# A change to a kernel

A Trainium2 kernel in Tile. Each change is traced through the code before it is run; then its result is given, and at the end why.

## The inputs

The reference program's inputs, by name, type and shape:

~~~text
x: float32 [64, 32, 256]
itok_B_1_198: int32 [64]
itok_B_0_7: int32 [64]
itok_B_0_6: int32 [64]
itok_B_0_15: int32 [64]
L0_cond_weights: float32 [200, 32, 32]
L0_attn_Wq: float32 [2048, 256]
L0_attn_Wk: float32 [2048, 256]
L0_attn_Wv: float32 [2048, 256]
L0_attn_Wg: float32 [2048, 256]
L0_attn_Wo: float32 [256, 2048]
L0_attn_Ws1: float32 [16, 256]
L0_attn_Ws2: float32 [1024, 16]
L0_attn_bs2: float32 [1024]
L0_attn_g_norm_weight: float32 [128]
L0_cond2_Wg: float32 [256, 1024]
L0_cond2_Wu: float32 [256, 1024]
L0_cond2_Wd: float32 [1024, 256]
L0_cond2_Ag: float32 [8, 256, 16]
L0_cond2_Bg: float32 [8, 16, 1024]
L0_cond2_Au: float32 [8, 256, 16]
L0_cond2_Bu: float32 [8, 16, 1024]
L0_cond2_Ad: float32 [8, 1024, 16]
L0_cond2_Bd: float32 [8, 16, 256]
L0_ffn_w1: float32 [682, 256]
L0_ffn_w3: float32 [682, 256]
L0_ffn_w2: float32 [256, 682]
L1_cond_W: float32 [256, 256]
L1_cond_A: float32 [8, 16, 256]
L1_cond_Bm: float32 [8, 256, 16]
L1_cond_scalings: float32 [8]
L1_attn_W_qkv: float32 [256, 768]
L1_attn_b_qkv: float32 [768]
L1_attn_W_dense: float32 [256, 256]
L1_attn_b_dense: float32 [256]
L1_cond2_W: float32 [16, 256, 256]
L1_cond2_b: float32 [16, 256]
L1_ffn_w_gate_up: float32 [1408, 256]
L1_ffn_w_down: float32 [256, 704]
~~~

## The kernel

This version passes the check below. Parts that the changes do not touch are left out, as marked.

~~~python
from contextlib import ExitStack
import numpy as np
import concourse.bass as bass
import concourse.tile as tile
from concourse import mybir
from concourse._compat import with_exitstack
F32 = mybir.dt.float32
I32 = mybir.dt.int32
AF = mybir.ActivationFunctionType
ALU = mybir.AluOpType
AX = mybir.AxisListType
P = 128
B = 64
T = 32
D = 256
NG = 16
# ... lines 17 to 34 left out
    same = p[:, None] // T == p[None, :] // T
# ... lines 36 to 69 left out
):
    nc = tc.nc
    MULT, ADD, SUB, MAX, MIN = ALU.mult, ALU.add, ALU.subtract, ALU.max, ALU.min
    keep = ctx.enter_context(tc.tile_pool(name="keep", bufs=1))
    psum = ctx.enter_context(tc.tile_pool(name="psum", bufs=8, space=bass.MemoryType.PSUM))
    def bank():
        return psum.tile([P, 512], F32, tag="ps", name="ps")
# ... lines 77 to 80 left out
    def const(name):
        lo, hi = _CONST[name]
        return ct[:, lo:hi]
    ident = const("ident")
    xq = []
    for q in range(8):
        t = keep.tile([P, 2, D], F32, tag=f"x{q}", name=f"x{q}")
# ... lines 88 to 90 left out
        xq.append(t)
    xg = [xq[g // 2][:, g % 2, :] for g in range(NG)]
# ... lines 93 to 102 left out
    def idx(name, of=itf):
        lo, hi = _IDX[name]
        return of[:, lo:hi]
    cidx = keep.tile([P, NG], I32, tag="cidx", name="cidx")
    nc.vector.tensor_scalar(cidx, idx("cond_tok"), 32.0, const("p_mod32"), MULT, ADD)
    eidx = keep.tile([P, B], I32, tag="eidx", name="eidx")
    nc.vector.tensor_scalar(eidx, idx("expert"), 128.0, const("p"), MULT, ADD)
    m7 = keep.tile([P, B], F32, tag="m7", name="m7")
    nc.vector.tensor_scalar(m7, idx("lora"), const("adapter"), None, ALU.is_equal)
    m6 = keep.tile([P, B], F32, tag="m6", name="m6")
    nc.vector.tensor_scalar(m6, idx("lora2"), const("adapter"), scal, ALU.is_equal, MULT)
    slots = ctx.enter_context(tc.tile_pool(name="slots", bufs=10))
    def slot(name, shape):
        return slots.tile(shape, F32, tag="slot", name=name)
    kept = ctx.enter_context(tc.tile_pool(name="kept", bufs=1))
    f1 = kept.tile([P, 2, 768], F32, tag="f1", name="f1")
    f3 = kept.tile([P, 2, 768], F32, tag="f3", name="f3")
    f2w = kept.tile([P, 6, D], F32, tag="f2w", name="f2w")
    f13 = kept.tile([P, 2, P], F32, tag="f13", name="f13")
    guT = kept.tile([P, 2, 1408], F32, tag="guT", name="guT")
    dnT = kept.tile([P, 6, D], F32, tag="dnT", name="dnT")
    def largest(s, r, v):
        nc.vector.tensor_reduce(s, v, AX.X, MAX, apply_absolute_value=True)
        nc.vector.tensor_scalar(s, s, 1.0 / 127.0, 1e-8, MULT, MAX)
        nc.vector.reciprocal(r, s)
    def rounded(v, s, r):
        nc.vector.tensor_scalar(v, v, r, ROUND, MULT, ADD)
        nc.vector.tensor_scalar(v, v, ROUND, 127.0, SUB, MIN)
        nc.vector.tensor_scalar(v, v, -127.0, s, MAX, MULT)
    def prepare(pool):
        for t, src in ((f1, f1T), (f3, f3T), (f2w, f2T)):
            nc.scalar.dma_start(out=t, in_=src.rearrange("(c p) f -> p c f", p=P))
        nc.gpsimd.memset(dnT[:64, 5, :], 0.0)
        rows = [(wgu[k * P : (k + 1) * P, :], D) for k in range(11)]
        rows += [(wdown[k * P : (k + 1) * P, :], 704) for k in range(2)]
        tiles = {}
# ... lines 139 to 145 stand in the diff
            flat = t.rearrange("p c f -> p (c f)")
            part = pool.tile([P, 1], F32, tag="part", name="part")
            yield
            nc.vector.tensor_reduce(part, flat, AX.X, ADD, apply_absolute_value=True)
            yield
            ps = bank()
            nc.tensor.matmul(ps[:, :1], lhsT=ones, rhs=part, start=True, stop=True)
            s = pool.tile([P, 1], F32, tag="tsc", name="tsc")
            nc.vector.tensor_scalar(s, ps[:, :1], 1.0 / (682 * 256), None, MULT)
            r = pool.tile([P, 1], F32, tag="trc", name="trc")
            nc.vector.reciprocal(r, s)
            for lo in (0, 768):
                v = flat[:, lo : lo + 768]
                yield
                nc.vector.tensor_scalar(v, v, r, ROUND, MULT, ADD)
                nc.vector.tensor_scalar(v, v, ROUND, 1.0, SUB, MIN)
                yield
                nc.vector.tensor_scalar(v, v, -1.0, s, MAX, MULT)
        for i, t in enumerate((f1, f3)):
            nc.gpsimd.tensor_copy(f13[:, :, i * 64 : (i + 1) * 64], t[:, :, 640:704])
        load_row(0)
        load_row(1)
        for k, (_, n) in enumerate(rows):
# ... lines 169 to 171 left out
            yield
            largest(s, r, t)
            rounded(t, s, r)
            yield
            if k < 11:
                ps = bank()
                for c in range(2):
                    nc.tensor.transpose(ps[:, c * P : (c + 1) * P], t[:, c * P : (c + 1) * P], ident)
                nc.scalar.copy(
                    guT[:, :, k * P : (k + 1) * P], ps[:, :D].rearrange("p (c f) -> p c f", c=2)
                )
            else:
                cols = slice((k - 11) * P, (k - 10) * P)
                ps, p5 = bank(), bank()
                for c in range(4):
                    nc.tensor.transpose(ps[:, c * P : (c + 1) * P], t[:, c * P : (c + 1) * P], ident)
                nc.tensor.transpose(p5[:, :P], t[:, 512:640], ident)
                nc.tensor.transpose(p5[:, P : 2 * P], t[:, 576:704], ident)
                nc.scalar.copy(dnT[:, 0:4, cols], ps.rearrange("p (c f) -> p c f", c=4))
# ... lines 191 to 196 stand in the diff
        preparing = prepare(s1.enter_context(tc.tile_pool(name="rows", bufs=2)))
        weights = {}
        def load_weights(hq):
            got = []
            for name, src in (("wq", wqT), ("wk", wkT), ("wv", wvT), ("wg", wgT)):
                t = slot(name, [P, 2, 512])
                cols = slice(hq * 512, (hq + 1) * 512)
                if name in ("wv", "wg"):
                    nc.sync.dma_start(out=t, in_=src[:, cols].rearrange("(c p) f -> p c f", p=P))
                else:
                    for c in range(2):
                        halves = src[c * P : (c + 1) * P, cols].rearrange(
                            "p (h half r) -> p half h r", h=4, half=2
                        )
                        for half in range(2):
                            nc.sync.dma_start(
                                out=t[:, c, half * 256 : (half + 1) * 256].rearrange(
                                    "p (h r) -> p h r", h=4
                                ),
                                in_=halves[:, half, :, :],
                            )
                got.append(t)
            t = slot("wo", [P, 4, D])
# ... lines 220 to 223 left out
        def scale_wo(hq):
            t = weights[hq][4]
            nc.vector.tensor_scalar(t, t, gnwt, None, MULT)
        ws1c = p1.tile([P, 2, 16], F32, tag="ws1c", name="ws1c")
        nc.sync.dma_start(out=ws1c, in_=ws1T.rearrange("(c p) r -> p c r", p=P))
        ws1 = p1.tile([P, 2, 4, 32], F32, tag="ws1", name="ws1")
        nc.vector.memset(ws1, 0.0)
        for i in range(4):
            nc.vector.tensor_copy(ws1[:, :, i, :16], ws1c)
        ws2 = p1.tile([P, 1024], F32, tag="ws2", name="ws2")
        for i in range(4):
            nc.sync.dma_start(out=ws2[32 * i : 32 * i + 17, :], in_=ws2T)
# ... lines 236 to 249 stand in the diff
                w4 = work.tile([P, 4, T], F32, tag="w4", name="w4")
                nc.vector.tensor_tensor(
                    w4,
                    cwt[:, g, :].unsqueeze(1).to_broadcast([P, 4, T]),
                    const("blk4").unsqueeze(2).to_broadcast([P, 4, T]),
                    MULT,
                )
                for c in range(2):
                    nc.tensor.matmul(
                        banks[c][:, gi * P : (gi + 1) * P],
                        lhsT=xg[g][:, c * P : (c + 1) * P],
                        rhs=w4.rearrange("p a b -> p (a b)"),
# ... lines 262 to 280 stand in the diff
        state = [{} for _ in steps]
        def at(i):
            hq, q = steps[i]
            return hq, q, weights[hq], hsT[q // 2], (q % 2) * 256, state[i]
        def project_qk(i, which, pr):
            hq, q, w, hs, lo, s = at(i)
            wt = w[0 if which == "q" else 1]
            ps = bank()
            for half in range(2):
                for c in range(2):
                    nc.tensor.matmul(
                        ps[:, half * 256 : (half + 1) * 256],
                        lhsT=wt[:, c, half * 256 + pr * P : half * 256 + (pr + 1) * P],
# ... lines 294 to 299 left out
            nc.vector.tensor_tensor(by_t(a.rearrange("p h t -> p (h t)")), by_t(ps), cosb, MULT)
            nc.vector.tensor_tensor(by_t(b.rearrange("p h t -> p (h t)")), by_t(ps), sinb, MULT)
            t = work.tile([P, 2, 256], F32, tag=f"{which}T", name=f"{which}T", bufs=2)
            nc.gpsimd.tensor_tensor(t[:, 0, :], a[:, 0, :], b[:, 1, :], SUB)
            nc.gpsimd.tensor_tensor(t[:, 1, :], a[:, 1, :], b[:, 0, :], ADD)
            s[which, pr] = t
        def by_parity(ap):
            return ap.rearrange("p (r e d) -> p r e d", r=2, e=2)
        def project_vg(i, which):
            hq, q, w, hs, lo, s = at(i)
            wt = w[2 if which == "v" else 3]
            for gi in range(2):
                ps = bank()
                for c in range(2):
                    nc.tensor.matmul(
# ... lines 315 to 321 stand in the diff
                    to, of = by_parity(t), by_parity(ps)
                    nc.scalar.activation(to[:, :, 0, :], of[:, :, 0, :], AF.Silu)
                    for half in range(2):
                        here, there = slice(half * 64, half * 64 + 64), slice(64 - half * 64, P - half * 64)
                        nc.scalar.activation(to[here, :, 1, :], of[there, :, 1, :], AF.Silu)
                s[which, gi] = t
# ... lines 328 to 339 stand in the diff
                        c0 = hq * 256 + i * P
                        l, m = ws2[rows, c0 : c0 + P], r[rows, lo : lo + 256]
                    nc.tensor.matmul(
                        banks[i][:, major * 256 : (major + 1) * 256], lhsT=l, rhs=m, start=True, stop=True
                    )
            for i in range(2):
                nc.scalar.activation(es[:, i::2, :], banks[i].rearrange("p (k m) -> p k m", k=2), AF.Exp)
            flat = es.rearrange("p k m -> p (k m)")
            nc.vector.tensor_scalar(flat, flat, E32, 1.0 / E32, MIN, MAX)
            s["es"] = es
        def quarters(product):
            for e in range(2):
                for at in range(2):
                    out = at ^ e
                    product(e, slice(64 * at, 64 * at + 64), slice(64 * out, 64 * out + 64))
        def cumsum(i):
            s = state[i]
            banks = [bank(), bank()]
            for gi in range(2):
                def product(e, rows, out):
                    nc.tensor.matmul(
                        banks[e][out, gi * P : (gi + 1) * P].rearrange("p (r m) -> p r m", r=2),
                        lhsT=const("pair")[rows, :],
                        rhs=by_parity(s["es"][:, gi, :])[rows, :, e, :], start=True, stop=True,
# ... lines 364 to 366 left out
            for e in range(2):
                nc.vector.reciprocal(t[:, e, :], banks[e][:, :256])
            s["enz"] = t
        def scores(i):
            s = state[i]
            banks = [bank(), bank()]
            for gi in range(2):
                for pr in range(2):
                    k = gi * 2 + pr
                    for half in range(2):
                        for e in range(2):
                            r = slice(64 * e, 64 * e + 64)
                            for bp in range(2):
                                tok = slice(gi * P + bp * 64, gi * P + bp * 64 + 64)
                                nc.tensor.matmul(
                                    banks[e][64 * bp : 64 * bp + 64, k * 64 : (k + 1) * 64],
                                    lhsT=s["k", pr][r, half, tok], rhs=s["q", pr][r, half, tok],
                                    start=(half == 0), stop=(half == 1),
                                )
            aT = work.tile([P, 2, 4, 64], F32, tag="aT", name="aT", bufs=1)
            for e in range(2):
                nc.vector.tensor_tensor(
                    aT[:, e, :, :], banks[e][:, :256].rearrange("p (k t) -> p k t", k=4),
                    const("pair_scaled").unsqueeze(1).to_broadcast([P, 4, 64]), MULT,
                )
            s["aT"] = aT
        def attend(i):
            s = state[i]
            banks = [bank(), bank()]
            for k in range(4):
                gi, pr = k // 2, k % 2
                def product(e, rows, out):
                    h = pr * 2 + e
                    nc.tensor.matmul(
                        banks[e][out, k * 64 : (k + 1) * 64], lhsT=s["aT"][rows, e, k, :],
                        rhs=s["es"][rows, gi, h * 64 : (h + 1) * 64], start=True, stop=True,
                    )
                quarters(product)
            ok = work.tile([P, 8, 64], F32, tag="ok", name="ok", bufs=1)
# ... lines 406 to 441 left out
        def mix(i):
            s = state[i]
            banks = [bank(), bank()]
# ... lines 445 to 463 left out
        def values(i):
# ... lines 465 to 467 left out
            po = [bank(), bank()]
            s["po"] = po
            for k in range(4):
                gi, pr = k // 2, k % 2
                def product(e, rows, out):
                    h = pr * 2 + e
                    nc.tensor.matmul(
                        po[e][out, k * P : (k + 1) * P], lhsT=s["w2T"][rows, e, k, :],
                        rhs=s["v", gi][rows, h * P : (h + 1) * P], start=True, stop=True,
                    )
                quarters(product)
            for e in range(2):
                for k in range(4):
                    sq = work.tile([P, P], F32, tag="sq", name="sq", bufs=1)
# ... lines 482 to 485 left out
        def norm(i):
            s = state[i]
            nc.vector.scalar_tensor_tensor(s["f"], s["f"], 1.0 / P, s["e2"], MULT, ADD)
# ... lines 489 to 491 left out
        def gate(i):
# ... lines 493 to 496 left out
            for e in range(2):
                for k in range(4):
                    gi, h = k // 2, k % 2 * 2 + e
                    nc.vector.scalar_tensor_tensor(
                        s["og", gi][:, h, :], s["po"][e][:, k * P : (k + 1) * P],
                        f2[:, e * 4 + k : e * 4 + k + 1], s["g", gi][:, h * P : (h + 1) * P], MULT, MULT,
                    )
        def turn_og(i):
            s = state[i]
            for gi in range(2):
                ps = bank()
                for h in range(4):
                    nc.tensor.transpose(ps[:, h * P : (h + 1) * P], s["og", gi][:, h, :], ident)
                t = work.tile([P, 4, P], F32, tag="ogT", name="ogT")
                to = t.rearrange("p (r e) t -> p r e t", e=2)
                of = ps.rearrange("p (r e t) -> p r e t", r=2, e=2)
                nc.scalar.copy(to[:, :, 0, :], of[:, :, 0, :])
                for half in range(2):
                    here, there = slice(half * 64, half * 64 + 64), slice(64 - half * 64, P - half * 64)
                    nc.scalar.copy(to[:, :, 1, here], of[:, :, 1, there])
                s["ogT", gi] = t
        def leave(i):
            hq, q, w, hs, lo, s = at(i)
            ps = bank()
            for gi in range(2):
                for h in range(4):
                    nc.tensor.matmul(
                        ps[:, gi * D : (gi + 1) * D], lhsT=s["ogT", gi][:, h, :], rhs=w[4][:, h, :],
                        start=(h == 0), stop=(h == 3),
                    )
            xf = xq[q].rearrange("p g f -> p (g f)")
            nc.vector.tensor_tensor(xf, ps, xf, ADD)
            s.clear()
        def turn(n):
# ... lines 531 to 551 stand in the diff
            on(n, project_vg, "g")
# ... lines 553 to 562 stand in the diff
                    scale_wo(n // 8)
        for _ in preparing:
            pass
# ... lines 566 to 604 stand in the diff
    dw = load_w("dw", [P, 2, D], wdense.rearrange("(c p) f -> p c f", p=P))
# ... lines 606 to 746 stand in the diff
        for gi in range(2):
            for o in range(2):
                ps = bank()
                for k in range(2):
                    nc.tensor.matmul(
                        ps[:, :384], lhsT=c["eT"][:, k, gi * P : (gi + 1) * P],
                        rhs=qkvw[:, k, o * 384 : (o + 1) * 384], start=(k == 0), stop=(k == 1),
                    )
                def part(ap, lo, n):
                    return ap.rearrange("p (h s d) -> p s h d", s=3, d=16)[:, lo : lo + n, :, :]
                bias = qkvb[:, o * 384 : (o + 1) * 384]
                nc.vector.tensor_tensor(
                    qk[:, gi, :, o * 8 : (o + 1) * 8, :], part(ps[:, :384], 0, 2), part(bias, 0, 2), ADD
                )
                for e in range(2):
                    def of_head(ap):
                        return part(ap, 2, 1)[:, 0, :, :].rearrange("p (i e) d -> p i e d", e=2)[:, :, e, :]
                    nc.vector.tensor_tensor(
                        vb[:, gi, o * 4 : (o + 1) * 4, e, e * 16 : (e + 1) * 16],
                        of_head(ps[:, :384]), of_head(bias), ADD,
                    )
        ra = work.tile([P, 64, 4], F32, tag="ra4", name="ra4", bufs=1)
        rb = work.tile([P, 64, 4], F32, tag="rb4", name="rb4", bufs=1)
        v = qk.rearrange("p g s h d -> p (g s h) d")
        def freq(name, lo, n):
            return const(name)[:, lo : lo + n].unsqueeze(1).to_broadcast([P, 64, n])
        nc.vector.tensor_tensor(ra, v[:, :, 0:4], freq("cos4", 0, 4), MULT)
        nc.vector.tensor_tensor(rb[:, :, 0:2], v[:, :, 2:4], freq("sin4", 0, 2), MULT)
        nc.vector.tensor_tensor(rb[:, :, 2:4], v[:, :, 0:2], freq("sin4", 2, 2), MULT)
        nc.vector.tensor_tensor(v[:, :, 0:4], ra, rb, ADD)
        c["qk"] = qk
    def turn_qk(ch):
        c = chunks[ch]
        pq, pk = bank(), bank()
        flat = c["qk"].rearrange("p g s h d -> p g s (h d)")
        for which, ps in ((0, pq), (1, pk)):
            for gi in range(2):
                for o in range(2):
                    k = gi * 2 + o
                    nc.tensor.transpose(
                        ps[:, k * P : (k + 1) * P], flat[:, gi, which, o * P : (o + 1) * P], ident
                    )
        qT = work.tile([P, 4, P], F32, tag="qT2", name="qT2", bufs=1)
        nc.scalar.mul(qT.rearrange("p k t -> p (k t)"), pq, 0.25)
        kb = work.tile([P, 16, 2, T], F32, tag="kb", name="kb", bufs=1)
        nc.vector.tensor_tensor(
            kb, by_batch(pk).unsqueeze(2).to_broadcast([P, 16, 2, T]),
            const("head2").unsqueeze(1).unsqueeze(3).to_broadcast([P, 16, 2, T]), MULT,
        )
        c["qT"], c["kb"] = qT, kb
    def attn_scores(ch, k):
        c = chunks[ch]
        if k == 0:
            c["banks"] = [bank() for _ in range(4)]
        banks = c["banks"]
        for b in range(4):
            for i in range(4):
                r = slice(32 * i, 32 * i + 32)
                nc.tensor.matmul(
                    banks[i][32 * b : 32 * b + 32, k * 64 : (k + 1) * 64],
# ... lines 807 to 812 left out
        s = work.tile([P, 2, 16, T], F32, tag="sc", name="sc", bufs=1)
# ... lines 814 to 837 left out
    def attn_values(ch, k):
# ... lines 839 to 841 left out
        banks = c["banks"]
        gi, o = k // 2, k % 2
# ... lines 844 to 860 left out
        ps = bank()
        for gi in range(2):
# ... lines 863 to 871 left out
    def fetch(ch, b):
        got = experts.setdefault(ch, {})
        if b < 8:
            at, table = eidx[:, ch * 8 + b : ch * 8 + b + 1], ew
            t = work.tile([P, 2, D], F32, tag="we", name="we", bufs=8)
            to = t.rearrange("p c f -> p (c f)")
            got[b] = t
        else:
# ... lines 880 to 882 left out
            to = got[8][:, b - 8, :]
        row = work.tile([P, 1], I32, tag="at", name="at", bufs=10)
# ... lines 885 to 893 left out
    def run_experts(ch, groups=(0, 1)):
        c = chunks[ch]
        got = experts[ch]
        bias = got[8]
        ps = bank()
        for gi in groups:
# ... lines 900 to 915 left out
        largest(s[:, :n], r[:, :n], y[:, g, :] if n > 1 else y[:, groups[0], :])
        for i, gi in enumerate(groups):
            rounded(y[:, gi, :], s[:, i : i + 1], r[:, i : i + 1])
    def turn_y(ch, groups=(0, 1)):
        c = chunks[ch]
        turned(lambda gi, k: c["y"][:, gi, k * P : (k + 1) * P], "", None, None, groups, c["y3T"])
    def quant_up(ch, gi):
        c = chunks[ch]
        h = work.tile([P, 704], F32, tag="h", name="h")
        for n in range(2):
            pair = []
            for lo in (n * 352, 704 + n * 352):
                ps = bank()
# ... lines 929 to 933 left out
                pair.append(ps)
            sg = work.tile([P, 352], F32, tag="sg2", name="sg2")
            nc.scalar.activation(sg, pair[0][:, :352], AF.Silu)
            nc.vector.tensor_tensor(h[:, n * 352 : (n + 1) * 352], pair[1][:, :352], sg, MULT)
        c["h", gi] = h
    def quant_h(ch, gi):
        h = chunks[ch]["h", gi]
# ... lines 941 to 944 left out
    def turn_h(ch, gi):
        c = chunks[ch]
        if gi == 0:
            c["h3T"] = work.tile([P, 2, 6, P], F32, tag="h3T", name="h3T", bufs=1)
        h, h3T = c["h", gi], c["h3T"]
        ps, last = bank(), bank()
        for k in range(4):
            nc.tensor.transpose(ps[:, k * P : (k + 1) * P], h[:, k * P : (k + 1) * P], ident)
        for k, lo in ((0, 512), (1, 576)):
            nc.tensor.transpose(last[:, k * P : (k + 1) * P], h[:, lo : lo + P], ident)
        nc.scalar.copy(h3T[:, gi, 0:4, :], ps.rearrange("p (k t) -> p k t", k=4))
        nc.scalar.copy(h3T[:, gi, 4:6, :], last[:, :256].rearrange("p (k t) -> p k t", k=2))
    def quant_down(ch, gi):
        c = chunks[ch]
        apart = ch == 7
        if gi == 0:
            c["res"] = work.tile([P, 2, D], F32, tag="res", name="res", bufs=1)
        if gi == 0 or apart:
            c["last"] = bank()
        ps, res = c["last"], c["res"]
        for k in range(6):
            nc.tensor.matmul(
                ps[:, gi * D : (gi + 1) * D], lhsT=c["h3T"][:, gi, k, :], rhs=dnT[:, k, :],
                start=(k == 0), stop=(k == 5),
            )
        if apart:
            nc.vector.tensor_tensor(res[:, gi, :], ps[:, gi * D : (gi + 1) * D], xq[ch][:, gi, :], ADD)
            nc.sync.dma_start(out=out[ch * 256 + gi * P : ch * 256 + (gi + 1) * P, :], in_=res[:, gi, :])
        elif gi == 1:
            nc.vector.tensor_tensor(res, two(ps), xq[ch], ADD)
            nc.sync.dma_start(
                out=out[ch * 256 : (ch + 1) * 256, :].rearrange("(g p) f -> p g f", p=P), in_=res
            )
    def turn2(n):
        def on(i, f, *a):
# ... lines 980 to 1006 stand in the diff
        on(n - 2, quant_h, 0)
        on(n - 1, fetch, 3)
        on(n, down_adapters)
        on(n - 1, fetch, 4)
        if not last:
            on(n - 2, quant_up, 1)
            on(n - 2, quant_h, 1)
        on(n - 1, fetch, 5)
        on(n, down)
# ... lines 1016 to 1019 left out
        on(n, ffn_up, 0)
        on(n - 1, attn_values, 1)
        on(n, ffn_up, 1)
        on(n - 1, attn_values, 2)
        on(n, ffn_up, 2)
        on(n - 1, attn_values, 3)
        on(n, ffn_up, 3)
        on(n - 1, fetch, 6)
        on(n, ffn_up, 4)
# ... lines 1029 to 1031 left out
        on(n, ffn_up, 5)
# ... lines 1033 to 1038 left out
        on(n, ffn_down)
# ... lines 1040 to 1044 left out
        on(n, linear_in)
# ... lines 1046 to 1050 left out
        on(n, linear_adapters)
        if last:
            on(n - 1, run_experts)
        on(n + 1, tokens_in)
        on(n, linear)
    def drain():
        quant_down(5, 0)
        qkv(7)
# ... lines 1059 to 1080 left out
        quant_down(6, 1)
        run_experts(7, (0,))
        run_experts(7, (1,))
        turn_y(7, (0,))
        quant_up(7, 0)
        quant_h(7, 0)
        turn_y(7, (1,))
        quant_up(7, 1)
        quant_h(7, 1)
# ... lines 1090 to 1096 stand in the diff
        drain()
def kernel(**inputs):
    import concourse.bacc as _bacc
    from concourse.bass_utils import run_bass_kernel_spmd as _run
    a = {k: np.asarray(v) for k, v in inputs.items()}
    def per_token(i):
        return np.repeat(i.reshape(NG, 4).T, T, axis=0)
    def to_all(i):
        return np.broadcast_to(i[None, :], (P, i.shape[0]))
    idxs = np.concatenate(
# ... lines 1107 to 1110 left out
        axis=1,
    )
    def ranks(m):
        return m.transpose(1, 0, 2).reshape(m.shape[1], -1)
    def padded(m, axis):
        pad = [(0, 0), (0, 0)]
        pad[axis] = (0, 768 - m.shape[axis])
        return np.pad(m, pad)
    arrays = {
        "x": a["x"].reshape(B * T, D),
        "consts": _constants(),
        "idxs": idxs,
        "condw": a["L0_cond_weights"].reshape(200 * 32, 32),
# ... lines 1124 to 1129 left out
        "ws2T": np.concatenate([a["L0_attn_Ws2"].T, a["L0_attn_bs2"][None, :]], axis=0),
        "gnw": a["L0_attn_g_norm_weight"][:, None],
        "cg": a["L0_cond2_Wg"],
        "cu": a["L0_cond2_Wu"],
        "cd": a["L0_cond2_Wd"],
        "ag": ranks(a["L0_cond2_Ag"]),
        "bg": a["L0_cond2_Bg"].reshape(P, 1024),
        "au": ranks(a["L0_cond2_Au"]),
        "bu": a["L0_cond2_Bu"].reshape(P, 1024),
        "ad": ranks(a["L0_cond2_Ad"]),
        "bd": a["L0_cond2_Bd"].reshape(P, D),
# ... lines 1141 to 1144 left out
        "laT": a["L1_cond_A"].reshape(P, D).T,
        "lb": a["L1_cond_Bm"].transpose(0, 2, 1).reshape(P, D),
# ... lines 1147 to 1151 left out
        "ew": a["L1_cond2_W"].reshape(16 * P, 2 * D),
# ... lines 1153 to 1158 left out
    for name, v in arrays.items():
        v = np.ascontiguousarray(v)
        sent[f"in_{name}"] = v
        args.append(
            nc.dram_tensor(f"in_{name}", v.shape, mybir.dt.from_np(v.dtype), kind="ExternalInput").ap()
        )
    args.append(nc.dram_tensor("out_0", (B * T, D), F32, kind="ExternalOutput").ap())
# ... lines 1166 to 1169 left out
~~~

## The check

Each version is built for the chip and then run in the instruction-level simulator with its race detector on. The run must end, and the outputs must be finite and agree with the reference within bounds. A version can fail by a data race, a semaphore race, a deadlock, NaN or inf, wrong values, a read of memory that it has not written, or a refusal by the build. The simulator fills memory that was never written with NaN and refuses most reads of bytes that still belong to an earlier tile. Tile gives a tile its slot at its first write; tiles of one tag take their slots in the order in which the code first writes them, while other ready work may be reordered; a deadlock over slots is found when the kernel is built. The race detector takes semaphore waits and drains, with what follows from them, as order. Queue order serves between TensorE's matmuls and transposes, except in the row-tile case below; on another engine it does not order a compute instruction's write after an earlier compute instruction's read, whatever the distance. It also counts as data races, when nothing orders them, two engines on one PSUM bank and 32-partition quadrant, reads included; two matmuls from different row tiles of one tiling mode into one bank and quadrant; and two Pool instructions in which different Q7 cores both read or both write the same 16 partitions, the cores being counted from each operand's start partition. A wait on an engine's compute instruction covers its earlier compute instructions. Most reads of SBUF or PSUM bytes last written under another tensor's name are refused, padding included.

## Change 1, to the kernel above

~~~diff
--- before.py
+++ after.py
@@ -139,7 +139,7 @@
         def load_row(k):
             if k < len(rows):
                 src, n = rows[k]
-                t = pool.tile([P, n], F32, tag=f"row{n}", name=f"row{n}")
+                t = pool.tile([P, n], F32, tag=f"row{n}", name=f"row{n}", bufs=2 if n == D else 1)
                 nc.scalar.dma_start(out=t, in_=src)
                 tiles[k] = t
         for t in (f1, f3, f2w):
@@ -191,6 +191,176 @@
                 nc.scalar.copy(dnT[:, 4, cols], p5[:, :P])
                 nc.scalar.copy(dnT[64:, 5, cols], p5[64:, P : 2 * P])
             load_row(k + 2)
+    def load(to, src):
+        nc.sync.dma_start(out=to, in_=src)
+        return to
+    mlp = {}
+    def load_mlp(part):
+        if part == 0:
+            mlp["adapters"] = adapters = slot("adapters", [P, 1024])
+            agau = adapters[:, :512].rearrange("p (i c r) -> p i c r", i=2, c=2)
+            with nc.allow_non_contiguous_dma(reason="ranks of an adapter"):
+                load(agau[:, 0, :, :], ag.rearrange("(c p) r -> p c r", p=P))
+                load(agau[:, 1, :, :], au.rearrange("(c p) r -> p c r", p=P))
+            mlp["agau"] = agau
+            mlp["la"] = load(
+                adapters[:, 512:768].rearrange("p (c f) -> p c f", c=2), laT.rearrange("(c p) f -> p c f", p=P)
+            )
+            mlp["lbt"] = load(adapters[:, 768:], lb)
+        if part < 2:
+            for name, src in (("cgt", cg), ("cut", cu)):
+                mlp[name, part] = load(
+                    slot(f"{name}{part}", [P, 2, 512]),
+                    src[:, part * 512 : (part + 1) * 512].rearrange("(c p) f -> p c f", p=P),
+                )
+        if part == 0:
+            mlp["bgt"] = load(slot("bgt", [P, 1024]), bg)
+            mlp["but"] = load(slot("but", [P, 1024]), bu)
+        if part == 2:
+            mlp["adt"] = slot("adt", [P, 8, P])
+            with nc.allow_non_contiguous_dma(reason="ranks of an adapter"):
+                load(mlp["adt"], ad.rearrange("(c p) r -> p c r", p=P))
+        if part >= 2:
+            i = part - 2
+            mlp["cdt", i] = load(
+                slot(f"cdt{i}", [P, 4, D]), cd[i * 512 : (i + 1) * 512, :].rearrange("(c p) f -> p c f", p=P)
+            )
+    first = ctx.enter_context(tc.tile_pool(name="first", bufs=1))
+    chunks = [{} for _ in range(8)]
+    def two(ap):
+        return ap.rearrange("p (g f) -> p g f", g=2)
+    def turned(of, name, pool, bufs=None, groups=(0, 1), to=None):
+        ps = bank()
+        for gi in groups:
+            for c in range(2):
+                nc.tensor.transpose(
+                    ps[:, c * 256 + gi * P : c * 256 + (gi + 1) * P], of(gi, c), ident
+                )
+        t = pool.tile([P, 2, 256], F32, tag=name, name=name, bufs=bufs) if to is None else to
+        cols = slice(groups[0] * P, (groups[-1] + 1) * P)
+        nc.scalar.copy(t[:, :, cols], ps.rearrange("p (c t) -> p c t", c=2)[:, :, cols])
+        return t
+    def of_batch(m, ch):
+        return m[:, ch * 8 : ch * 8 + 8].unsqueeze(2).to_broadcast([P, 8, T])
+    def by_batch(ap):
+        return ap.rearrange("p (b t) -> p b t", t=T)
+    def tokens_in(ch):
+        c = chunks[ch]
+        c["xT"] = turned(lambda gi, k: xq[ch][:, gi, k * P : (k + 1) * P], "xT", first, 2)
+    def adapters_in(ch):
+        c = chunks[ch]
+        ps = bank()
+        for i in range(2):
+            for k in range(2):
+                nc.tensor.matmul(
+                    ps[:, i * 256 : (i + 1) * 256], lhsT=mlp["agau"][:, i, k, :], rhs=c["xT"][:, k, :],
+                    start=(k == 0), stop=(k == 1),
+                )
+        u = first.tile([P, 2, 256], F32, tag="u", name="u")
+        for i in range(2):
+            nc.vector.tensor_tensor(
+                by_batch(u[:, i, :]), by_batch(ps[:, i * 256 : (i + 1) * 256]), of_batch(m7, ch), MULT
+            )
+        c["u"] = u
+        c["hT"] = first.tile([P, 8, 256], F32, tag="hT", name="hT")
+    def gate_up(ch, k):
+        c = chunks[ch]
+        cols = slice(k * P, (k + 1) * P)
+        part = slice(k % 4 * P, (k % 4 + 1) * P)
+        ps = bank()
+        for i, (wt, bt) in enumerate(((mlp["cgt", k // 4], mlp["bgt"]), (mlp["cut", k // 4], mlp["but"]))):
+            o = ps[:, i * 256 : (i + 1) * 256]
+            for j in range(2):
+                nc.tensor.matmul(o, lhsT=wt[:, j, part], rhs=c["xT"][:, j, :], start=(j == 0), stop=False)
+            nc.tensor.matmul(o, lhsT=bt[:, cols], rhs=c["u"][:, i, :], start=False, stop=True)
+        sg = first.tile([P, 256], F32, tag="sg", name="sg", bufs=2)
+        nc.scalar.activation(sg, ps[:, :256], AF.Silu)
+        nc.vector.tensor_tensor(c["hT"][:, k, :], ps[:, 256:], sg, MULT)
+    def down_adapters(ch):
+        c = chunks[ch]
+        ps = bank()
+        for k in range(8):
+            nc.tensor.matmul(
+                ps[:, :256], lhsT=mlp["adt"][:, k, :], rhs=c["hT"][:, k, :], start=(k == 0), stop=(k == 7)
+            )
+        ud = big.tile([P, 256], F32, tag="ud", name="ud")
+        nc.vector.tensor_tensor(by_batch(ud), by_batch(ps[:, :256]), of_batch(m7, ch), MULT)
+        c["ud"] = ud
+    def down(ch):
+        c = chunks[ch]
+        ps = bank()
+        for i in range(2):
+            o = ps[:, i * 256 : (i + 1) * 256]
+            for k in range(8):
+                nc.tensor.matmul(
+                    o, lhsT=mlp["cdt", k // 4][:, k % 4, i * P : (i + 1) * P], rhs=c["hT"][:, k, :],
+                    start=(k == 0), stop=False,
+                )
+            nc.tensor.matmul(o, lhsT=bdt[:, i * P : (i + 1) * P], rhs=c["ud"], start=False, stop=True)
+        yT = big.tile([P, 2, 256], F32, tag="yT", name="yT")
+        nc.scalar.copy(yT.rearrange("p c t -> p (c t)"), ps)
+        c["yT"] = yT
+        c["gT"] = first.tile([P, 8, 256], F32, tag="hT", name="gT")
+    def ffn_up(ch, k):
+        c = chunks[ch]
+        yT, gT = c["yT"], c["gT"]
+        ps = bank()
+        sg = first.tile([P, 256], F32, tag="sg", name="sg", bufs=2)
+        if k < 5:
+            for i, wt in enumerate((f1, f3)):
+                for j in range(2):
+                    nc.tensor.matmul(
+                        ps[:, i * 256 : (i + 1) * 256], lhsT=wt[:, j, k * P : (k + 1) * P],
+                        rhs=yT[:, j, :], start=(j == 0), stop=(j == 1),
+                    )
+            nc.scalar.activation(sg, ps[:, :256], AF.Silu)
+            nc.vector.tensor_tensor(gT[:, k, :], ps[:, 256:], sg, MULT)
+        else:
+            for j in range(2):
+                nc.tensor.matmul(
+                    ps[:, :256], lhsT=f13[:, j, :], rhs=yT[:, j, :], start=(j == 0), stop=(j == 1)
+                )
+            nc.scalar.activation(sg[:64, :], ps[:64, :256], AF.Silu)
+            nc.vector.tensor_tensor(gT[:64, 5, :], ps[64:, :256], sg[:64, :], MULT)
+    def ffn_down(ch):
+        c = chunks[ch]
+        ps = bank()
+        for gi in range(2):
+            for k in range(6):
+                n = P if k < 5 else 64
+                nc.tensor.matmul(
+                    ps[:, gi * D : (gi + 1) * D], lhsT=c["gT"][:n, k, gi * P : (gi + 1) * P],
+                    rhs=f2w[:n, k, :], start=(k == 0), stop=(k == 5),
+                )
+        x = xq[ch].rearrange("p g f -> p (g f)")
+        nc.vector.tensor_tensor(x, ps, x, ADD)
+    def linear_in(ch):
+        c = chunks[ch]
+        c["xT"] = turned(lambda gi, k: xq[ch][:, gi, k * P : (k + 1) * P], "xT", first, 2)
+        nc.gpsimd.tensor_tensor(xq[ch], xq[ch], db.unsqueeze(1).to_broadcast([P, 2, D]), ADD)
+    def linear_adapters(ch):
+        c = chunks[ch]
+        ps = bank()
+        for k in range(2):
+            nc.tensor.matmul(
+                ps[:, :256], lhsT=mlp["la"][:, k, :], rhs=c["xT"][:, k, :], start=(k == 0), stop=(k == 1)
+            )
+        xa = big.tile([P, 256], F32, tag="xa", name="xa")
+        nc.vector.tensor_tensor(by_batch(xa), by_batch(ps[:, :256]), of_batch(m6, ch), MULT)
+        c["xa"] = xa
+    def linear(ch):
+        c = chunks[ch]
+        ps = bank()
+        for i in range(2):
+            o = ps[:, i * 256 : (i + 1) * 256]
+            for k in range(2):
+                nc.tensor.matmul(
+                    o, lhsT=lw[:, k, i * P : (i + 1) * P], rhs=c["xT"][:, k, :], start=(k == 0), stop=False
+                )
+            nc.tensor.matmul(o, lhsT=mlp["lbt"][:, i * P : (i + 1) * P], rhs=c["xa"], start=False, stop=True)
+        eT = big.tile([P, 2, 256], F32, tag="eT", name="eT", bufs=2)
+        nc.scalar.copy(eT.rearrange("p c t -> p (c t)"), ps)
+        c["eT"] = eT
     with ExitStack() as s1:
         p1 = s1.enter_context(tc.tile_pool(name="p1", bufs=1))
         work = s1.enter_context(tc.tile_pool(name="work", bufs=2))
@@ -236,14 +406,14 @@
         load_weights(0)
         load_weights(1)
         cwt = p1.tile([P, NG, T], F32, tag="cwt", name="cwt")
-        for g in range(NG):
-            nc.gpsimd.indirect_dma_start(
-                out=cwt[:, g, :], out_offset=None, in_=condw,
-                in_offset=bass.IndirectOffsetOnAxis(ap=cidx[:, g : g + 1], axis=0),
-            )
-        hsT = []
-        for q in range(4):
-            t = p1.tile([P, 2, 512], F32, tag=f"hsT{q}", name=f"hsT{q}")
+        def gather(q):
+            for g in range(q * 4, q * 4 + 4):
+                nc.gpsimd.indirect_dma_start(
+                    out=cwt[:, g, :], out_offset=None, in_=condw,
+                    in_offset=bass.IndirectOffsetOnAxis(ap=cidx[:, g : g + 1], axis=0),
+                )
+        hsT = [p1.tile([P, 2, 512], F32, tag=f"hsT{q}", name=f"hsT{q}") for q in range(4)]
+        def condition(q):
             banks = [bank(), bank()]
             for gi in range(4):
                 g = q * 4 + gi
@@ -262,19 +432,23 @@
                         start=True, stop=True,
                     )
             for c in range(2):
-                nc.scalar.copy(t[:, c, :], banks[c])
-            hsT.append(t)
-        rT = []
-        for q in range(4):
-            t = p1.tile([P, 512], F32, tag=f"rT{q}", name=f"rT{q}")
+                nc.scalar.copy(hsT[q][:, c, :], banks[c])
+        rT = [p1.tile([P, 512], F32, tag=f"rT{q}", name=f"rT{q}") for q in range(2)]
+        def low_rank(q):
+            half = slice(q % 2 * 64, q % 2 * 64 + 64)
             ps = bank()
             for c in range(2):
                 nc.tensor.matmul(
                     ps, lhsT=ws1[:, c, :, :].rearrange("p i r -> p (i r)"), rhs=hsT[q][:, c, :],
                     start=(c == 0), stop=(c == 1),
                 )
-            nc.scalar.activation(t, ps, AF.Identity, bias=const("row16"))
-            rT.append(t)
+            nc.scalar.activation(rT[q // 2][half, :], ps[half, :], AF.Identity, bias=const("row16")[half, :])
+        for q in range(4):
+            gather(q)
+        for q in range(4):
+            condition(q)
+        for q in range(4):
+            low_rank(q)
         cosb = const("cos").unsqueeze(1).to_broadcast([P, 16, T])
         sinb = const("sin").unsqueeze(1).to_broadcast([P, 16, T])
         steps = [(hq, q) for hq in range(4) for q in range(8)]
@@ -315,7 +489,7 @@
                         ps, lhsT=hs[:, c, lo + gi * P : lo + (gi + 1) * P], rhs=wt[:, c, :],
                         start=(c == 0), stop=(c == 1),
                     )
-                t = work.tile([P, 512], F32, tag=which, name=which, bufs=4)
+                t = work.tile([P, 512], F32, tag=which, name=which, bufs=2 if which == "v" else 3)
                 if which == "v":
                     nc.scalar.copy(t, ps)
                 else:
@@ -328,12 +502,12 @@
         E32 = float(np.exp(np.float32(32.0)))
         def slots_exp(i):
             hq, q, w, hs, lo, s = at(i)
-            r = rT[q // 2]
+            r, low = rT[q // 4], q // 2 % 2 * 64
             es = work.tile([P, 4, 256], F32, tag="es", name="es")
             banks = [bank(), bank()]
             for major in range(2):
                 for i in range(2):
-                    rows = slice(32 * i, 32 * i + 17)
+                    rows = slice(low + 32 * i, low + 32 * i + 17)
                     if major == 0:
                         l, m = r[rows, lo + i * P : lo + (i + 1) * P], ws2[rows, hq * 256 : (hq + 1) * 256]
                     else:
@@ -531,21 +705,35 @@
             def on(i, f, *a):
                 if 0 <= i < len(steps):
                     f(i, *a)
+            def more(count=1):
+                if n >= len(steps) - 1:
+                    for _ in range(count):
+                        next(beyond)
             def ahead():
                 if 2 <= n < len(steps):
                     next(preparing, None)
             on(n, scores)
+            if n == len(steps):
+                more(2)
             on(n - 1, mix)
             on(n + 1, slots_exp)
+            if n == len(steps) - 1:
+                more()
             on(n - 2, leave)
+            if n < len(steps) + 1:
+                more()
             on(n + 1, project_qk, "q", 0)
             on(n + 1, project_qk, "k", 0)
             on(n - 1, values)
             on(n, attend)
+            if n < len(steps) + 1:
+                more()
             on(n + 1, cumsum)
             on(n - 1, norm)
             on(n + 1, project_qk, "q", 1)
             on(n + 1, project_qk, "k", 1)
+            if n == len(steps):
+                more(2)
             on(n - 1, gate)
             on(n, weigh)
             on(n, project_vg, "v")
@@ -553,10 +741,23 @@
             ahead()
             on(n, turn_qe)
             on(n - 1, turn_og)
+            if n == len(steps):
+                more()
             ahead()
         with tc.manual_schedule():
+            def chunk_0():
+                tokens_in(0)
+                yield
+                adapters_in(0)
+                yield
+                for k in range(8):
+                    gate_up(0, k)
+                    yield
+            beyond = chunk_0()
             for n in range(-1, len(steps) + 2):
                 turn(n)
+                if n in (25, 30, 31, 33):
+                    load_mlp((25, 30, 31, 33).index(n))
                 if n in (8, 16):
                     load_weights(n // 8 + 1)
                 if n % 8 == 0 and n < 32:
@@ -566,39 +767,9 @@
     w = ctx.enter_context(tc.tile_pool(name="w", bufs=1))
     big = ctx.enter_context(tc.tile_pool(name="big", bufs=1))
     work = ctx.enter_context(tc.tile_pool(name="work2", bufs=2))
-    def load(to, src):
-        nc.sync.dma_start(out=to, in_=src)
-        return to
     def load_w(name, shape, src):
         return load(w.tile(shape, F32, tag=name, name=name), src)
-    adapters = slot("adapters", [P, 1024])
-    agau = adapters[:, :512].rearrange("p (i c r) -> p i c r", i=2, c=2)
-    with nc.allow_non_contiguous_dma(reason="ranks of an adapter"):
-        load(agau[:, 0, :, :], ag.rearrange("(c p) r -> p c r", p=P))
-        load(agau[:, 1, :, :], au.rearrange("(c p) r -> p c r", p=P))
-    cgt, cut = [], []
-    def load_gate_up(half):
-        for to, name, src in ((cgt, "cgt", cg), (cut, "cut", cu)):
-            to.append(load(
-                slot(f"{name}{half}", [P, 2, 512]),
-                src[:, half * 512 : (half + 1) * 512].rearrange("(c p) f -> p c f", p=P),
-            ))
-    load_gate_up(0)
-    bgt = load(slot("bgt", [P, 1024]), bg)
-    but = load(slot("but", [P, 1024]), bu)
-    load_gate_up(1)
-    adt = slot("adt", [P, 8, P])
-    with nc.allow_non_contiguous_dma(reason="ranks of an adapter"):
-        load(adt, ad.rearrange("(c p) r -> p c r", p=P))
-    cdt = [
-        load(slot(f"cdt{i}", [P, 4, D]), cd[i * 512 : (i + 1) * 512, :].rearrange("(c p) f -> p c f", p=P))
-        for i in range(2)
-    ]
     bdt = load_w("bdt", [P, D], bd)
-    la = adapters[:, 512:768].rearrange("p (c f) -> p c f", c=2)
-    lbt = adapters[:, 768:]
-    load(la, laT.rearrange("(c p) f -> p c f", p=P))
-    load(lbt, lb)
     lw = load_w("lw", [P, 2, D], lwT.rearrange("(c p) f -> p c f", p=P))
     qkvw = load_w("qkvw", [P, 2, 768], wqkv.rearrange("(c p) f -> p c f", p=P))
     qkvb = load_w("qkvb", [P, 768], bqkv.partition_broadcast(P))
@@ -606,141 +777,6 @@
     db = load_w("db", [P, D], bdense.partition_broadcast(P))
     vb = w.tile([P, 2, 8, 2, 32], F32, tag="vb", name="vb")
     nc.gpsimd.memset(vb.rearrange("p g i e d -> p (g i e d)"), 0.0)
-    chunks = [{} for _ in range(8)]
-    def two(ap):
-        return ap.rearrange("p (g f) -> p g f", g=2)
-    def turned(of, name, pool, bufs=None, groups=(0, 1), to=None):
-        ps = bank()
-        for gi in groups:
-            for c in range(2):
-                nc.tensor.transpose(
-                    ps[:, c * 256 + gi * P : c * 256 + (gi + 1) * P], of(gi, c), ident
-                )
-        t = pool.tile([P, 2, 256], F32, tag=name, name=name, bufs=bufs) if to is None else to
-        cols = slice(groups[0] * P, (groups[-1] + 1) * P)
-        nc.scalar.copy(t[:, :, cols], ps.rearrange("p (c t) -> p c t", c=2)[:, :, cols])
-        return t
-    def of_batch(m, ch):
-        return m[:, ch * 8 : ch * 8 + 8].unsqueeze(2).to_broadcast([P, 8, T])
-    def by_batch(ap):
-        return ap.rearrange("p (b t) -> p b t", t=T)
-    def tokens_in(ch):
-        c = chunks[ch]
-        c["xT"] = turned(lambda gi, k: xq[ch][:, gi, k * P : (k + 1) * P], "xT", big, 2)
-    def adapters_in(ch):
-        c = chunks[ch]
-        ps = bank()
-        for i in range(2):
-            for k in range(2):
-                nc.tensor.matmul(
-                    ps[:, i * 256 : (i + 1) * 256], lhsT=agau[:, i, k, :], rhs=c["xT"][:, k, :],
-                    start=(k == 0), stop=(k == 1),
-                )
-        u = big.tile([P, 2, 256], F32, tag="u", name="u")
-        for i in range(2):
-            nc.vector.tensor_tensor(
-                by_batch(u[:, i, :]), by_batch(ps[:, i * 256 : (i + 1) * 256]), of_batch(m7, ch), MULT
-            )
-        c["u"] = u
-        c["hT"] = big.tile([P, 8, 256], F32, tag="hT", name="hT")
-    def gate_up(ch, k):
-        c = chunks[ch]
-        cols = slice(k * P, (k + 1) * P)
-        part = slice(k % 4 * P, (k % 4 + 1) * P)
-        ps = bank()
-        for i, (wt, bt) in enumerate(((cgt[k // 4], bgt), (cut[k // 4], but))):
-            o = ps[:, i * 256 : (i + 1) * 256]
-            for j in range(2):
-                nc.tensor.matmul(o, lhsT=wt[:, j, part], rhs=c["xT"][:, j, :], start=(j == 0), stop=False)
-            nc.tensor.matmul(o, lhsT=bt[:, cols], rhs=c["u"][:, i, :], start=False, stop=True)
-        sg = work.tile([P, 256], F32, tag="sg", name="sg")
-        nc.scalar.activation(sg, ps[:, :256], AF.Silu)
-        nc.vector.tensor_tensor(c["hT"][:, k, :], ps[:, 256:], sg, MULT)
-    def down_adapters(ch):
-        c = chunks[ch]
-        ps = bank()
-        for k in range(8):
-            nc.tensor.matmul(
-                ps[:, :256], lhsT=adt[:, k, :], rhs=c["hT"][:, k, :], start=(k == 0), stop=(k == 7)
-            )
-        ud = big.tile([P, 256], F32, tag="ud", name="ud")
-        nc.vector.tensor_tensor(by_batch(ud), by_batch(ps[:, :256]), of_batch(m7, ch), MULT)
-        c["ud"] = ud
-    def down(ch):
-        c = chunks[ch]
-        ps = bank()
-        for i in range(2):
-            o = ps[:, i * 256 : (i + 1) * 256]
-            for k in range(8):
-                nc.tensor.matmul(
-                    o, lhsT=cdt[k // 4][:, k % 4, i * P : (i + 1) * P], rhs=c["hT"][:, k, :],
-                    start=(k == 0), stop=False,
-                )
-            nc.tensor.matmul(o, lhsT=bdt[:, i * P : (i + 1) * P], rhs=c["ud"], start=False, stop=True)
-        yT = big.tile([P, 2, 256], F32, tag="yT", name="yT")
-        nc.scalar.copy(yT.rearrange("p c t -> p (c t)"), ps)
-        c["yT"] = yT
-        c["gT"] = big.tile([P, 8, 256], F32, tag="hT", name="gT")
-    def ffn_up(ch, k):
-        c = chunks[ch]
-        yT, gT = c["yT"], c["gT"]
-        ps = bank()
-        sg = work.tile([P, 256], F32, tag="sg", name="sg")
-        if k < 5:
-            for i, wt in enumerate((f1, f3)):
-                for j in range(2):
-                    nc.tensor.matmul(
-                        ps[:, i * 256 : (i + 1) * 256], lhsT=wt[:, j, k * P : (k + 1) * P],
-                        rhs=yT[:, j, :], start=(j == 0), stop=(j == 1),
-                    )
-            nc.scalar.activation(sg, ps[:, :256], AF.Silu)
-            nc.vector.tensor_tensor(gT[:, k, :], ps[:, 256:], sg, MULT)
-        else:
-            for j in range(2):
-                nc.tensor.matmul(
-                    ps[:, :256], lhsT=f13[:, j, :], rhs=yT[:, j, :], start=(j == 0), stop=(j == 1)
-                )
-            nc.scalar.activation(sg[:64, :], ps[:64, :256], AF.Silu)
-            nc.vector.tensor_tensor(gT[:64, 5, :], ps[64:, :256], sg[:64, :], MULT)
-    def ffn_down(ch):
-        c = chunks[ch]
-        ps = bank()
-        for gi in range(2):
-            for k in range(6):
-                n = P if k < 5 else 64
-                nc.tensor.matmul(
-                    ps[:, gi * D : (gi + 1) * D], lhsT=c["gT"][:n, k, gi * P : (gi + 1) * P],
-                    rhs=f2w[:n, k, :], start=(k == 0), stop=(k == 5),
-                )
-        x = xq[ch].rearrange("p g f -> p (g f)")
-        nc.vector.tensor_tensor(x, ps, x, ADD)
-    def linear_in(ch):
-        c = chunks[ch]
-        c["xT"] = turned(lambda gi, k: xq[ch][:, gi, k * P : (k + 1) * P], "xT", big, 2)
-        nc.gpsimd.tensor_tensor(xq[ch], xq[ch], db.unsqueeze(1).to_broadcast([P, 2, D]), ADD)
-    def linear_adapters(ch):
-        c = chunks[ch]
-        ps = bank()
-        for k in range(2):
-            nc.tensor.matmul(
-                ps[:, :256], lhsT=la[:, k, :], rhs=c["xT"][:, k, :], start=(k == 0), stop=(k == 1)
-            )
-        xa = big.tile([P, 256], F32, tag="xa", name="xa")
-        nc.vector.tensor_tensor(by_batch(xa), by_batch(ps[:, :256]), of_batch(m6, ch), MULT)
-        c["xa"] = xa
-    def linear(ch):
-        c = chunks[ch]
-        ps = bank()
-        for i in range(2):
-            o = ps[:, i * 256 : (i + 1) * 256]
-            for k in range(2):
-                nc.tensor.matmul(
-                    o, lhsT=lw[:, k, i * P : (i + 1) * P], rhs=c["xT"][:, k, :], start=(k == 0), stop=False
-                )
-            nc.tensor.matmul(o, lhsT=lbt[:, i * P : (i + 1) * P], rhs=c["xa"], start=False, stop=True)
-        eT = big.tile([P, 2, 256], F32, tag="eT", name="eT", bufs=2)
-        nc.scalar.copy(eT.rearrange("p c t -> p (c t)"), ps)
-        c["eT"] = eT
     def qkv(ch):
         c = chunks[ch]
         qk = work.tile([P, 2, 2, 16, 16], F32, tag="qk", name="qk", bufs=1)
@@ -980,27 +1016,35 @@
             if 0 <= i < 8:
                 f(i, *a)
         last = n == 7
-        on(n, adapters_in)
-        on(n - 1, qkv)
-        on(n, gate_up, 0)
-        on(n, gate_up, 1)
+        begun = n == 0
+        if not begun:
+            on(n, adapters_in)
+            on(n - 1, qkv)
+            on(n, gate_up, 0)
+            on(n, gate_up, 1)
         on(n - 1, turn_qk)
-        on(n, gate_up, 2)
+        if not begun:
+            on(n, gate_up, 2)
         on(n - 2, experts_in)
-        on(n, gate_up, 3)
+        if not begun:
+            on(n, gate_up, 3)
         on(n - 1, attn_scores, 0)
         on(n - 2, run_experts)
         on(n - 1, attn_scores, 1)
-        on(n, gate_up, 4)
+        if not begun:
+            on(n, gate_up, 4)
         on(n - 1, attn_scores, 2)
-        on(n, gate_up, 5)
+        if not begun:
+            on(n, gate_up, 5)
         on(n - 1, attn_scores, 3)
         on(n - 1, fetch, 0)
-        on(n, gate_up, 6)
+        if not begun:
+            on(n, gate_up, 6)
         on(n - 1, attn_exp)
         on(n - 1, fetch, 1)
         on(n - 2, turn_y)
-        on(n, gate_up, 7)
+        if not begun:
+            on(n, gate_up, 7)
         on(n - 1, attn_weights)
         on(n - 1, fetch, 2)
         on(n - 2, quant_up, 0)
@@ -1090,7 +1134,6 @@
         for gi in range(2):
             turn_h(7, gi)
             quant_down(7, gi)
-    tokens_in(0)
     with tc.manual_schedule():
         for n in range(8):
             turn2(n)
~~~

### Trace

1. Hunks in order.
 - `load_row`: tag `row704` drops from 2 slots to 1; `row256` keeps 2.
 - The phase-two helpers move ahead of `s1`. Weights now live in the dict `mlp`, loaded by `load_mlp(part)` from tag `slot`.
 - New pool `first` holds `xT` (2 bufs), `u`, `hT` and `sg` (2 bufs).
 - The gather, condition and low-rank loops become functions. `rT` goes from four tiles to two, packed by 64-partition halves.
 - `v` drops from 4 to 2 bufs and `g` from 4 to 3.
 - `slots_exp` uses rows at `low + 32 * i`.
 - `turn` gains `more`, which steps `chunk_0`. `load_mlp` runs after turns 25, 30, 31 and 33.
 - Old definitions and `tokens_in(0)` go. `turn2(0)` skips `adapters_in`, `qkv` and the `gate_up` calls.

2. `row704`. `rows` has 11 entries with n = 256 (k = 0..10) and two with n = 704 (k = 11, 12). Two rows are loaded up front, and the body of k ends with `load_row(k + 2)`. First trip, k = 0: row 2 is written after row 0's transposes, so two `row256` slots suffice. Middle trip, k = 5: row 7 follows row 5, and only row 6 is alive. At the end of k = 9, row 11 takes the one `row704` slot.

3. At the end of k = 10, `load_row(12)` traces `nc.scalar.dma_start(out=t, in_=src)` into a second `row704` tile. Does anything free row 11 before that? Its readers are `largest(s, r, t)`, `rounded(t, s, r)` and the transposes `nc.tensor.transpose(ps[:, c * P ...], t[...], ident)` with k = 11. All of them are traced after `load_row(12)`, behind further `yield`s. The only slot is therefore held by a tile whose last reader comes later in written order.

4. Could the scheduler simply hold that load back while the rest goes on? `prepare` is stepped by `ahead()` inside `with tc.manual_schedule():`. The name says that written order is kept, though its implementation is not printed. Counting yields: six for each of three ternary tiles is 18, plus two for each of 13 rows, about 44. With at least the two printed `ahead()` calls per turn from n = 2, row 12 is reached by about turn 23, well before turn 31, so the trailing `for _ in preparing` outside the block does not rescue it.

5. The wait under kept order: the load sits on ScalarE's queue, and it waits for the row-11 transposes on TensorE. Between the two calls lie two yields, roughly a turn. In it TensorE must run work such as `cumsum`, whose `rhs` is `s["es"]`, written by ScalarE's `AF.Exp` in `slots_exp`. That Exp is written behind the stalled load on ScalarE, and under kept order it stays there. TensorE's matmuls also keep program order, so the row-11 transposes are never reached. The cycle is load(12), then row-11 transposes, then cumsum, then Exp, then load(12). Tile detects such a slot cycle at build time.

6. `v` with 2 slots: `project_vg(n, "v")` writes two tiles in turn n. The step n-1 pair is last read by `values(n-1)`, which precedes it in the turn. At n = 0 both slots are fresh; at n = 31 the pair of step 30 has been read. That is enough.

7. `g` with 3 slots: `gate(n-1)` reads both old tiles before `project_vg(n, "g")`. The tile behind `s["og", gi]` is created in unprinted lines. If it is separate from `g`, two slots would already serve.

8. `rT` packing. `low_rank(q)` writes `rT[q // 2][half, :]` with half 0:64 or 64:128. The reader takes step q in 0..7, with `hsT[q // 2]`, `rT[q // 4]` and `low = q // 2 % 2 * 64`. For q = 5: hsT[2], rT[1], low 0, which matches low_rank(2). For q = 7: hsT[3], rT[1], low 64. Rows are 0:17, 32:49, 64:81 and 96:113, legal row tile starts, and `ws2` is loaded at all four. Within one call `banks[i]` receives only row tile `low + 32 * i`, so different row tiles do not meet in one bank.

9. Slots of `load_mlp`. Part 0 writes five tiles after turn 25; the five tiles of hq 2 end with `leave(23)` in that very turn. Part 1 takes two after turn 30, when `project_qk(31)` has used wq and wk. Part 2 takes two after turn 31, behind `project_vg(31)`. Part 3 takes one after turn 33, behind `leave(31)`. Each load has its free slots in written order, and these loads wait only on the sync queue.

10. `beyond` has 1 + 1 + 8 = 10 yields. Turn 31 consumes 1 + 1 + 1 = 3; turn 32 consumes 2 + 1 + 1 + 2 + 1 = 7. The total is 10, so there is no StopIteration and `gate_up(0, 7)` is emitted. `tokens_in(0)` in turn 31 reads `xq[0]`, final since `leave(24)` in turn 26. `gate_up(0, 4)` onward reads part 1, loaded after turn 30.

11. Names: `big`, `bdt`, `lw` and `db` are closure names assigned before their callers run in `turn2`. `hT` with one slot: `gT` is first written in `ffn_up`, after `down` has read `hT`, and the next chunk's `hT` follows `ffn_down`. Space: `first` takes 16 KiB; rT, v, g and row704 give back 4 + 4 + 2 + 2.75 KiB. Growth is small, and the total cannot be formed from the printed lines.

12. Weighing: packing, slots, the generator count and moved names hold. The fault is step 3: a look-ahead of two rows over a single `row704` slot, with the waiting load at the head of ScalarE's queue. The forecast is a slot deadlock found at build. What remains uncertain is whether the manual schedule lets other ScalarE work pass the held load.

Verdict before the run: it deadlocks (chance of passing: 14 in 100).

### Result

The version deadlocked.

~~~text
DeadlockException: Deadlock detected!
Tile cut0_7670 (needed by I-7671, InstDMACopy from kernel.py::195) is waiting for a slot of tag 'slot' of pool 'slots' (bufs=10); all of that tag's slots are held by adapters_7663, cgt0_7668, wg_2789, wg_5086, wk_5079, wo_2791, wo_5088, wq_5074, wv_2787, wv_5084.
Tile row704_6778 (needed by I-6779, InstDMACopy from kernel.py::143) is waiting for a slot of tag 'row704' (without tag= or offset=, a tile's tag is its name) of pool 'rows' (bufs=1); all of that tag's slots are held by row704_6491.
If the tiles on a line above must be live at the same time, raise bufs= for their tag or give some of them another tag.
  line 1209, in kernel: with tile.TileContext(nc) as tc:
~~~

## Trying a fix

Steps 3 and 5 found it: `row704_6778` is row 12, held out by `row704_6491`, row 11, with bufs=1. `cut0_7670` is a consequence: turn 23 never releases `wv_2787`. Row 12 must be loaded after row 11's transposes; this keeps the saved slot.

~~~diff
--- before.py
+++ after.py
@@ -191,5 +191,6 @@
                 nc.scalar.copy(dnT[:, 4, cols], p5[:, :P])
                 nc.scalar.copy(dnT[64:, 5, cols], p5[64:, P : 2 * P])
-            load_row(k + 2)
+            if k != 10:
+                load_row(k + 2 if k < 10 else k + 1)
     def load(to, src):
         nc.sync.dma_start(out=to, in_=src)
~~~

Rows 2 to 11 load as before, k = 10 loads nothing, and k = 11 loads row 12 behind its own transposes, so the wait points backwards. The yield count stays the same, and the `slot` line should clear with turn 23. Turns beyond that, with `chunk_0` and `load_mlp`, have not been seen to run. The space total, 16 KiB against 12.75 KiB given back, is also unproven. These risks seem moderate. Chance of passing: 80 in 100.

The patched version passed the check.

The run confirms that loading row 12 behind row 11's transposes clears both waits, and that the later turns and the space total hold; the patched version was not run on a chip. The patch cures the fault for the check and keeps the single `row704` slot. It gives up the overlap of row 12's load with row 11's `largest`, `rounded` and transposes. Space apart, the second slot that the change took away would also remove the wait.

## Why change 1 failed

The deciding rule, from the stated check, is that a tile gets its slot at its first write, in written order within a tag. With one slot, a load written before the last reader of the tile that holds the slot has to wait for that reader. It deadlocks here because row 11's transposes need work that is queued behind the load on ScalarE. Before the change `row704` had two slots for its two rows, so neither load waited for the other row's readers.

On a chip. The build stops while the instructions are being ordered, so no program exists and nothing reaches a chip.

The trace in hindsight. The forecast before the run was right, and steps 3 to 5 decided it. Recounted: 18 + 26 = 44 yields; the early load of row 12 falls in step 41 of `prepare`, in turn 22, and row 11's transposes in step 43, in turn 23. `more` steps 3 + 7 = 10 times, and `first` takes 16 KiB.

Step 4 rested on a guess, that `tc.manual_schedule()` keeps written order; the build's deadlock supports it. Step 7 left open where the `og` tile lives; the patched version passes with three `g` slots, so they are enough. Step 9's counts hold: the `cut0` wait appears only because turn 23 was never completed, and it goes without any change to `slot`. The patched version keeps the packing, slot counts and generator that steps 6 to 11 cleared, and its pass settles the space total that step 11 could not form.

To carry over. When a tag's `bufs` is cut, compare it with the prefetch distance of the loop that fills it: where `tc.manual_schedule()` keeps written order, a load written before the last reader of the tile holding the only slot deadlocks if work that this reader needs is queued behind the load on the same engine.
